# A change to a kernel

A Trainium2 kernel in Tile for eight cores. Each change is traced through the code before it is run; then its result is given, and at the end why.

## The inputs

From the reference program:

~~~python
kernel_name = 'mk_recurrent_d1_jaxref_r4_c8fdad'
~~~

The reference program's inputs, by name, type and shape, before any split over the cores:

~~~text
L0_attn_x: bfloat16 [4, 1024, 256]
L0_attn_w_qkv: bfloat16 [768, 256]
L0_attn_w_out: bfloat16 [256, 256]
L0_ffn_wqkv: bfloat16 [2, 256, 1536]
L0_ffn_q_scale: bfloat16 [2, 64]
L0_ffn_k_scale: bfloat16 [2, 64]
L0_ffn_wo: bfloat16 [2, 512, 256]
L0_ffn_ln_g: bfloat16 [2, 256]
L0_ffn_ln_b: bfloat16 [2, 256]
L0_ffn_w1: bfloat16 [2, 256, 1364]
L0_ffn_b1: bfloat16 [2, 1364]
L0_ffn_w2: bfloat16 [2, 682, 256]
L0_ffn_b2: bfloat16 [2, 256]
~~~

## The kernel

This version passes the check below. Lines that stand in the diff are not repeated here, as marked.

~~~python
import numpy as np
import ml_dtypes
from concourse import mybir
import concourse.bass as bass
BF = mybir.dt.bfloat16
F32 = mybir.dt.float32
H16 = mybir.dt.float16
A = mybir.AluOpType
F = mybir.ActivationFunctionType
NEG = -1e20
HID = 682
CH = [(0, 128), (128, 128), (256, 128), (384, 128), (512, 128), (640, 42)]
def input_shard_spec():
    return {"L0_attn_x": (("core_a", "core_b"), None, None)}
def _pack(c, dt):
    off, o, parts = {}, 0, []
    for k, v in c.items():
        off[k] = (o, v.shape[1])
        parts.append(v)
        o += v.shape[1]
    return np.concatenate(parts, 1).astype(dt), off
def _consts():
    p = np.arange(128)
    col = np.arange(128)
    j = p[:, None]
    i = col[None, :]
    prev = np.where(i <= j, 0.0, NEG)
    own = np.where(i >= j, 0.0, NEG)
    c = {"ident": np.eye(128)}
    perm = np.zeros((128, 256))
    for sw in range(2):
        for hh in range(2):
            for cc in range(4):
                for s in range(2):
                    for f in range(8):
# ... lines 36 to 51 stand in the diff
        w = np.zeros((128, 128))
        for cc in range(4):
            g[32 * cc + 16, 8 * (4 * k + cc) + 7] = 1.0
            b[8 * (4 * k + cc):8 * (4 * k + cc) + 8, 32 * cc:32 * cc + 16] = 1.0
            hl = (cc % 2) * 4 + 2 * (k % 2) + cc // 2
            for d in range(16):
                w[hl * 16 + d, 32 * cc + d] = 1.0
        c[f"gden{k}"] = g
        c[f"gbc{k}"] = b
        if k < 2:
            c[f"wpad{k}"] = w
    for kd in range(2):
        m = np.full((128, 256), -1.0 / 256)
        m[p, kd * 128 + p] += 1.0
        c[f"cen{kd}"] = m
    c["oct"] = (p[:, None] % 8 == np.arange(512)[None, :] // 64) * 1.0
    c["ones256"] = np.full((128, 128), 1.0 / 256)
    late = c
    t = np.arange(-128, 512)
    f = p % 32
    inv = 1.0 / 10000.0 ** (2.0 * f / 64)
    ang = t[None, :] * inv[:, None]
# ... lines 74 to 80 stand in the diff
    def tab(t):
        ang = t[None, :] * inv8[:, None]
        return [np.cos(ang), sg[:, None] * np.sin(ang)]
    gtab, hm, sm = [], [], []
    for h in range(2):
        gtab.append(np.concatenate(tab(np.arange(512)) + tab(np.arange(-512, 0) if h else np.arange(512, 1024)), 1))
        hm.append(np.concatenate([prev if h else np.full((128, 128), NEG), own, prev, own], 1))
        gm = (((p % 32) // 8)[:, None] == np.arange(4)[None, :]) * 1.0
        one = lambda v: np.full((128, 1), v)
        sm.append(np.concatenate([one(float(h)), gm, one(1e-5), one(-30.0), one(15 * np.log(2.0)), one(-15.0),
                                  one(15 * np.log(2.0) + np.log(16.0)), one(0.0), np.zeros((128, 5))], 1))
    bf = ml_dtypes.bfloat16
    return (_pack(early, bf), _pack(late, bf), _pack(tl, np.float16), np.concatenate(gtab, 0).astype(np.float16),
# ... lines 94 to 100 stand in the diff
    tl_d = nc.inline_tensor(tl, name="ctab")
    gt_d = nc.inline_tensor(gtab, name="cgtab")
    hm_d = nc.inline_tensor(hm, name="chmask")
    sm_d = nc.inline_tensor(sm, name="csmall")
    x = ins["L0_attn_x"][0]
    out = outs[0].rearrange("b l d -> (b l) d")
    groups = [list(range(8))]
    from contextlib import ExitStack
    es = ExitStack()
    sb = es.enter_context(tc.sbuf_pool(name="sb", bufs=1))
    wk = es.enter_context(tc.sbuf_pool(name="wk", bufs=2)); w0 = es.enter_context(tc.sbuf_pool(name="w0", bufs=1))
# ... lines 112 to 120 stand in the diff
        return pM.tile(list(shape), dt, name=name, tag="mm")
    S.preload_act_table_set("natural_log_exp_and_others")
    pid = nc.partition_id()
    half = pid % 2
    es.enter_context(nc.allow_non_contiguous_dma("tiny parameter vectors"))
    ld = nc.sync.dma_start
    xt = sb.tile([128, 8, 256], BF, name="xt")
    ld(out=xt[:, 4:8, :], in_=x[bass.ds(half * 512, 512), :].rearrange("(a p) d -> p a d", p=128))
    ld(out=xt[:, 0:4, :], in_=x[bass.ds(512 - half * 512, 512), :].rearrange("(a p) d -> p a d", p=128))
    sm_t = sb.tile([128, 16], F32, name="smt")
    ld(out=sm_t[:], in_=sm_d[bass.ds(half * 128, 128), :])
    ce = sb.tile([128, early.shape[1]], BF, name="ce")
    ld(out=ce[:], in_=early_d[:, :])
    wqkv, wvl, wo, w1, w2 = [], [], [], [], []
    def load_qkv(l):
        t = p4.tile([128, 2, 1024], BF, name=f"wqkr{l}", tag="k4")
        ld(out=t[:], in_=ins["L0_ffn_wqkv"][l].rearrange("(k p) e -> p k e", p=128)[:, :, 0:1024])
        wqkv.append(t)
        t = sb.tile([128, 2, 512], BF, name=f"wv{l}")
        ld(out=t[:], in_=ins["L0_ffn_wqkv"][l].rearrange("(k p) e -> p k e", p=128)[:, :, 1024:1536])
        wvl.append(t)
    def load_ffn(l):
        t = sb.tile([128, 4, 256], BF, name=f"wo{l}")
        ld(out=t[:], in_=ins["L0_ffn_wo"][l].rearrange("(k p) e -> p k e", p=128))
        wo.append(t)
        t = sb.tile([128, 2, 2 * HID], BF, name=f"w1{l}")
        ld(out=t[:], in_=ins["L0_ffn_w1"][l].rearrange("(k p) e -> p k e", p=128))
        w1.append(t)
        t = sb.tile([128, 6, 256], BF, name=f"w2{l}")
        ld(out=t[:, 0:5, :], in_=ins["L0_ffn_w2"][l][0:640].rearrange("(k p) e -> p k e", p=128))
        ld(out=t[0:42, 5, :], in_=ins["L0_ffn_w2"][l][640:682])
        w2.append(t)
    load_qkv(0)
    qs32 = sb.tile([32, 2, 2, 2], BF, name="qs32")
    ld(out=qs32[:, 0], in_=ins["L0_ffn_q_scale"].rearrange("l (s f) -> f l s", f=32))
    ld(out=qs32[:, 1], in_=ins["L0_ffn_k_scale"].rearrange("l (s f) -> f l s", f=32))
    ct = sb.tile([128, tl.shape[1]], H16, name="ct")
    ld(out=ct[:], in_=tl_d[:, :])
# ... lines 159 to 165 stand in the diff
    hm_t = sb.tile([128, 512], BF, name="hmt")
    ld(out=hm_t[:], in_=hm_d[bass.ds(half * 128, 128), :])
    load_ffn(0)
    lgb = sb.tile([128, 2, 2, 2], BF, name="lgb")
    ld(out=lgb[:, 0], in_=ins["L0_ffn_ln_g"].rearrange("l (k p) -> p l k", p=128))
    ld(out=lgb[:, 1], in_=ins["L0_ffn_ln_b"].rearrange("l (k p) -> p l k", p=128))
    b1t = sb.tile([128, 4, 6], BF, name="b1t")
    b1v = ins["L0_ffn_b1"].rearrange("l (a h) -> (l a) h", a=2)
    for a in range(4):
        ld(out=b1t[:, a, 0:5], in_=b1v[a, 0:640].rearrange("(k p) -> p k", p=128))
    ld(out=b1t[0:42, :, 5], in_=b1v[:, 640:682].rearrange("a p -> p a"))
    b2t = sb.tile([128, 2, 2], BF, name="b2t")
    ld(out=b2t[:], in_=ins["L0_ffn_b2"].rearrange("l (k p) -> p l k", p=128))
    load_qkv(1)
    load_ffn(1)
    wos = sb.tile([128, 2, 256], BF, name="wos")
    ld(out=wos[:], in_=ins["L0_attn_w_out"].rearrange("(a p) d -> p a d", p=128))
    b2r = sb.tile([1, 256], BF, name="b2r")
    ld(out=b2r[:], in_=ins["L0_ffn_b2"][1:2, :])
    hflag = sm_t[:, 0:1]
    eps, cg, cln, cl, clk = (sm_t[:, k:k + 1] for k in (5, 6, 7, 8, 9))
    def C(n):
        for tt, of in ((ce, eoff), (cl_t, loff), (ct, toff)):
            if n in of:
                o, w = of[n]
# ... lines 191 to 213 stand in the diff
            V.bn_aggr(mv[:, a, :], st[:, a, :])
        S.activation(rs[:, sl], mv[:, sl, 1], F.Ln, bias=eps)
        S.activation(rs[:, sl], rs[:, sl], F.Exp, scale=-0.5)
        for a in range(4 * hb, 4 * hb + 4):
            V.tensor_scalar(out=xn[:, a, :], in0=xt[:, a, :], scalar1=mv[:, a, 0:1], scalar2=rs[:, a:a + 1],
                            op0=A.subtract, op1=A.mult)
        for kd in range(2):
# ... lines 221 to 258 stand in the diff
            cc.wait_inc(recv, 16, acquire=[ev[:]])
# ... lines 260 to 384 stand in the diff
            for pr in range(4):
# ... lines 386 to 391 stand in the diff
        for o in range(2):
# ... lines 393 to 400 stand in the diff
        lv = w0.tile([128, 512], F32, name="lv", tag="f3")
# ... lines 402 to 540 stand in the diff
    with tc.collective(replica_groups=groups, shared_outs=[e[:] for e in evs], sems=4) as cc:
        for t in range(4):
            p = mm("fp", (128, 256))
            for ci, (c0, cw) in enumerate(CH):
                T.matmul(p[:], ht[0:cw, ci, t * 128:t * 128 + 128], w2[1][0:cw, ci, :], start=(ci == 0), stop=False)
# ... lines 546 to 555 stand in the diff
            cc.wait_inc(cc.sems[t], 16, acquire=[evs[t][:]])
    for t in range(4):
        nc.sync.dma_start(out=ov[t], in_=evs[t][:])
    es.close()
~~~

## The check

Each version is built for the chip and then run in the instruction-level simulator with its race detector on. The run must end, and the outputs must be finite and agree with the reference within bounds. A version can fail by a data race, a semaphore race, a deadlock, NaN or inf, wrong values, a read of memory that it has not written, or a refusal by the build. The simulator fills memory that was never written with NaN and refuses most reads of bytes that still belong to an earlier tile. Tile gives a tile its slot at its first write; tiles of one tag take their slots in the order in which the code first writes them, while other ready work may be reordered; a deadlock over slots is found when the kernel is built.

## Change 1, to the kernel above

~~~diff
--- before.py
+++ after.py
@@ -36,16 +36,12 @@
                         perm[hh * 64 + cc * 16 + s * 8 + f, sw * 128 + hh * 64 + (s ^ sw) * 32 + cc * 8 + f] = 1.0
     c["perm"] = perm
     c["rep"] = (p[:, None] == col[None, :] % 32) * 1.0
-    for hg in range(2):
-        c[f"ssq{hg}"] = (col[None, :] // 16 == 4 * hg + p[:, None] // 32) * 1.0
-        c[f"kone{hg}"] = (np.arange(8)[None, :] == 4 * hg + p[:, None] // 32) * 1.0
-        c[f"bcq{hg}"] = (p[:, None] == 16 * (4 * hg + col[None, :] // 32)) * 1.0
+    for qk in range(2):
+        for hg in range(2):
+            c[f"ssq{qk}{hg}"] = (col[None, :] // 8 == 8 * qk + 4 * hg + p[:, None] // 32) * 1.0
+            c[f"bc{qk}{hg}"] = (p[:, None] == 8 * (8 * qk + 4 * hg + col[None, :] // 32)) * 1.0
     early = c
     c = {"mask": np.concatenate([prev, own, prev, own], 1)}
-    for e in range(2):
-        c[f"den{e}"] = np.broadcast_to((np.arange(32)[None, :] // 16 == e) * 1.0, (128, 32))
-    for q in range(4):
-        c[f"bcd{q}"] = (p[:, None] == 16 * (2 * q + col[None, :] // 64)) * 1.0
     for k in range(4):
         g = np.zeros((128, 135))
         b = np.zeros((128, 128))
@@ -74,7 +70,7 @@
     base = (2.0 * f + 0.4 * 64) / (1.4 * 64)
     sc = base[:, None] ** ((t[None, :] - 192) / 64.0)
     tl = {"lqc": (8.0 * np.cos(ang) * sc)[:, 128:], "lqs": (8.0 * np.sin(ang) * sc)[:, 128:],
-          "lkc": np.cos(ang) / sc / 16.0, "lks": np.sin(ang) / sc / 16.0}
+          "lkc": np.cos(ang) / sc, "lks": np.sin(ang) / sc}
     f8 = p % 8
     inv8 = 1.0 / 10000.0 ** (f8 / 8.0)
     sg = np.where((p // 32) % 2 == 1, 1.0, -1.0)
@@ -94,7 +90,17 @@
             np.concatenate(hm, 0).astype(bf), np.concatenate(sm, 0).astype(np.float32))
 def kernel(tc, ins, outs):
     nc = tc.nc
-    V, S, G, T = nc.vector, nc.scalar, nc.gpsimd, nc.tensor
+    class Ordered:
+        def __init__(self, eng):
+            self.eng = eng
+        def __getattr__(self, name):
+            f = getattr(self.eng, name)
+            def call(*a, **k):
+                r = f(*a, **k)
+                tc.keep_in_program_order(r)
+                return r
+            return call
+    V, S, G, T = Ordered(nc.vector), Ordered(nc.scalar), Ordered(nc.gpsimd), Ordered(nc.tensor)
     (early, eoff), (late, loff), (tl, toff), gtab, hm, sm = _consts()
     early_d = nc.inline_tensor(early, name="cearly")
     late_d = nc.inline_tensor(late, name="clate")
@@ -112,9 +118,7 @@
     pp = es.enter_context(tc.sbuf_pool(name="pp", bufs=4))
     p4 = es.enter_context(tc.sbuf_pool(name="p4", bufs=4))
     gk = es.enter_context(tc.sbuf_pool(name="gk", bufs=2))
-    gp = es.enter_context(tc.sbuf_pool(name="gp", bufs=4))
     pS = es.enter_context(tc.psum_pool(name="pS", bufs=2))
-    pG = es.enter_context(tc.psum_pool(name="pG", bufs=2))
     pA = es.enter_context(tc.psum_pool(name="pA", bufs=1))
     pM = es.enter_context(tc.psum_pool(name="pM", bufs=3))
     def mm(name="mm", shape=(128, 512), dt=F32):
@@ -159,7 +163,7 @@
     wg = ins["L0_attn_w_qkv"]
     wst = p4.tile([128, 6, 256], BF, name="wst", tag="k4")
     ld(out=wst[:], in_=wg.rearrange("(a p) d -> p a d", p=128))
-    gt_t = sb.tile([128, 2048], H16, name="gtt")
+    gt_t = sb.tile([128, 2048], H16, name="gtt", tag="gs")
     ld(out=gt_t[:], in_=gt_d[bass.ds(half * 128, 128), :])
     cl_t = sb.tile([128, late.shape[1]], BF, name="clt")
     ld(out=cl_t[:], in_=late_d[:, :])
@@ -191,23 +195,31 @@
                 return tt[:, o:o + w]
     ident = C("ident")
     wqkp = []
-    def permute_qk(l, eng):
+    def permute_qk(l, engs):
         t = sb.tile([128, 2, 2, 4, 128], BF, name=f"wqkp{l}")
         for qk in range(2):
             for kd in range(2):
                 for s in range(2):
-                    eng.tensor_copy(t[:, kd, qk].rearrange("p (hg s) (c f) -> p s hg c f", s=2, f=32)[:, s],
-                                    wqkv[l][:, kd, qk * 512:qk * 512 + 512].rearrange("p (hg c s f) -> p s hg c f", c=4, s=2, f=32)[:, s])
+                    engs[qk].tensor_copy(t[:, kd, qk].rearrange("p (hg s) (c f) -> p s hg c f", s=2, f=32)[:, s],
+                                         wqkv[l][:, kd, qk * 512:qk * 512 + 512].rearrange("p (hg c s f) -> p s hg c f", c=4, s=2, f=32)[:, s])
         wqkp.append(t)
+    def ecopy(eng, out_, in_):
+        if eng is S:
+            S.activation(out_, in_, F.Copy)
+        else:
+            eng.tensor_copy(out_, in_)
     st = sb.tile([128, 8, 6], F32, name="st")
     mv = sb.tile([128, 8, 2], F32, name="mv")
     rs = sb.tile([128, 8], F32, name="rs")
-    nmr = sb.tile([128, 8], F32, name="nmr")
     xn = p4.tile([128, 8, 256], H16, name="xn", tag="k4")
-    xnT = sb.tile([128, 2, 1024], H16, name="xnT")
+    xnT = sb.tile([128, 2, 1024], H16, name="xnT", tag="xg")
     identh = sb.tile([128, 128], H16, name="identh")
-    V.tensor_copy(identh[:], ident)
-    for hb in (1, 0):
+    vt = sb.tile([128, 5, 8, 66], H16, name="vt")
+    gV = sb.tile([128, 8, 16, 32], H16, name="gV")
+    G.memset(vt[:, :, :, 64:66], 1.0)
+    G.memset(gV[:], 1.0)
+    XF0 = sb.tile([128, 2, 642], H16, name="XF0")
+    def norm_in(hb):
         sl = slice(4 * hb, 4 * hb + 4)
         for a in range(4 * hb, 4 * hb + 4):
             V.bn_stats(st[:, a, :], xt[:, a, :])
@@ -221,38 +233,39 @@
             pt = mm("xtp", (128, 512), H16)
             for a in range(4):
                 T.transpose(pt[:, a * 128:a * 128 + 128], xn[:, 4 * hb + a, kd * 128:kd * 128 + 128], identh[:])
-            V.tensor_copy(xnT[:, kd, 512 * hb:512 * hb + 512], pt[:])
-    XF = sb.tile([128, 2, 642], H16, name="XF0")
-    V.tensor_copy(XF[:, :, 129:641], xnT[:, :, 512:1024])
-    V.tensor_scalar(out=XF[:, :, 0:129], in0=xnT[:, :, 383:512], scalar1=hflag, scalar2=None, op0=A.mult)
-    permute_qk(0, V)
+            ecopy((S, V)[kd], xnT[:, kd, 512 * hb:512 * hb + 512], pt[:])
+            if hb:
+                G.tensor_copy(XF0[:, kd, 129:641], xnT[:, kd, 512:1024])
+            else:
+                V.tensor_scalar(out=XF0[:, kd, 0:129], in0=xnT[:, kd, 383:512], scalar1=hflag, scalar2=None, op0=A.mult)
+    V.tensor_copy(identh[:], ident)
+    norm_in(1)
+    norm_in(0)
+    permute_qk(0, (V, G))
     rp = mm("repp", (128, 8))
     T.matmul(rp[:], C("rep")[0:32], qs32[:].rearrange("p a b c -> p (a b c)"), start=True, stop=True)
     qskf = sb.tile([128, 2, 2, 2], F32, name="qskf")
     V.tensor_copy(qskf[:].rearrange("p a b c -> p (a b c)"), rp[:])
     qskn = sb.tile([128, 2, 2, 2], F32, name="qskn")
     V.tensor_scalar(out=qskn[:], in0=qskf[:], scalar1=-1.0, scalar2=None, op0=A.mult)
-    qtab, ktab = [], []
-    def prep(l):
-        res = []
-        for qk, (cn, sn, w_) in enumerate((("lqc", "lqs", 512), ("lkc", "lks", 640))):
-            tb = sb.tile([128, 4, w_], H16, name=f"tab{l}{qk}", tag=f"tab{qk}")
-            s1, s2, n2 = qskf[:, qk, l, 0:1], qskf[:, qk, l, 1:2], qskn[:, qk, l, 1:2]
-            for k, (src, sc) in enumerate(((cn, s1), (sn, n2), (cn, s2), (sn, s1))):
-                V.tensor_scalar(out=tb[:, k, :], in0=C(src), scalar1=sc, scalar2=None, op0=A.mult)
-            res.append(tb)
-        qtab.append(res[0])
-        ktab.append(res[1])
-    prep(0)
+    tabs_l = {}
+    def prep(l, qk):
+        cn, sn, w_ = (("lqc", "lqs", 512), ("lkc", "lks", 640))[qk]
+        tb = sb.tile([128, 4, w_], H16, name=f"tab{l}{qk}", tag=f"tab{qk}")
+        s1, s2, n2 = qskf[:, qk, l, 0:1], qskf[:, qk, l, 1:2], qskn[:, qk, l, 1:2]
+        for k, (src, sc) in enumerate(((cn, s1), (sn, n2), (cn, s2), (sn, s1))):
+            V.tensor_scalar(out=tb[:, k, :], in0=C(src), scalar1=sc, scalar2=None, op0=A.mult)
+        tabs_l[l, qk] = tb
     lgf = sb.tile([128, 2, 2, 2], F32, name="lgf")
-    G.tensor_copy(lgf[:], lgb[:])
     b2f = sb.tile([128, 2, 2], F32, name="b2f")
-    G.tensor_copy(b2f[:], b2t[:])
     b1f = sb.tile([128, 4, 6], F32, name="b1f")
-    G.tensor_copy(b1f[:, :, 0:5], b1t[:, :, 0:5])
-    G.tensor_copy(b1f[0:42, :, 5:6], b1t[0:42, :, 5:6])
+    def small():
+        G.tensor_copy(lgf[:], lgb[:])
+        G.tensor_copy(b2f[:], b2t[:])
+        G.tensor_copy(b1f[:, :, 0:5], b1t[:, :, 0:5])
+        G.tensor_copy(b1f[0:42, :, 5:6], b1t[0:42, :, 5:6])
     def exchange(src, n, name):
-        ev = p4.tile([128, 8, n], H16, name=f"ev{name}", tag="k4" if n > 64 else f"ev{name}") if n > 64 else sb.tile([128, 8, n], H16, name=f"ev{name}")
+        ev = p4.tile([128, 8, n], H16, name=f"ev{name}", tag="k4") if n > 64 else sb.tile([128, 8, n], H16, name=f"ev{name}")
         with tc.collective(replica_groups=groups, shared_outs=[ev[:]], sems=1) as cc:
             (recv,) = cc.sems
             cc.remote_dma_broadcast_einops(ev[:], src, remote_sem=recv, repeat="R p f -> S p R f")
@@ -260,125 +273,258 @@
         return ev
     vpid = nc.vector.partition_id()
     slot = (vpid // 2) * 2
-    def layer(l, XF):
-        def wcol(kd, base, hg, s):
-            return wqkp[l][:, kd, base // 512, 2 * hg + s, :]
+    gQ = sb.tile([128, 2, 4, 512], H16, name="gQ")
+    gK = sb.tile([128, 2, 1024], H16, name="gK")
+    sS = []
+    gO = sb.tile([128, 4, 512], BF, name="gO")
+    wqT = sb.tile([128, 2, 2, 2, 2, 128], BF, name="wqT")
+    wvT = sb.tile([128, 2, 256], BF, name="wvT")
+    def gproj(th, ch, qk):
+        tabs = [gt_t[:, (2 * (1 - th) + k) * 512:(2 * (1 - th) + k) * 512 + 512] for k in range(2)]
+        ts = []
+        for sw in range(2):
+            p = mm("gp2")
+            for kd in range(2):
+                T.matmul(p[:], wqT[:, kd, qk, ch, sw, :], xnT[:, kd, 512 * th:512 * th + 512], start=(kd == 0), stop=(kd == 1))
+            r = gk.tile([128, 512], H16, name=f"gr{sw}")
+            ecopy(S, r[:], p[:])
+            t = gk.tile([128, 512], H16, name=f"gt{sw}")
+            V.tensor_tensor(out=t[:], in0=r[:], in1=tabs[sw], op=A.mult)
+            ts.append(t)
+        if qk:
+            V.tensor_tensor(out=gK[:, ch, 512 * th:512 * th + 512], in0=ts[0][:], in1=ts[1][:], op=A.add)
+        else:
+            t = gk.tile([128, 512], H16, name="gq", tag="gr0")
+            V.tensor_tensor(out=t[:], in0=ts[0][:], in1=ts[1][:], op=A.add)
+            for c in range(4):
+                V.tensor_scalar(out=gQ[:, ch, c, :], in0=t[:], scalar1=sm_t[:, 1 + c:2 + c], scalar2=None, op0=A.mult)
+    def gval(a):
+        p = mm("gv")
+        for b in range(2):
+            for kd in range(2):
+                T.matmul(p[:, b * 256:b * 256 + 256], xnT[:, kd, (a + b) * 128:(a + b) * 128 + 128], wvT[:, kd, :], start=(kd == 0), stop=(kd == 1))
+        ecopy(S, gV[:, a:a + 2, :, 0:16], p[:].rearrange("p (b h d) -> p b h d", b=2, d=16))
+    def gprep():
+        for kd in range(2):
+            for qk in (1, 0):
+                pt = mm("wqp")
+                for ch in range(2):
+                    T.matmul(pt[:, ch * 256:ch * 256 + 256], wst[:, 2 * qk + ch, kd * 128:kd * 128 + 128], C("perm"), start=True, stop=True)
+                ecopy(S, wqT[:, kd, qk].rearrange("p a b c -> p (a b c)"), pt[:])
+            pt = mm("wvp", (128, 256), BF)
+            for a in range(2):
+                T.transpose(pt[:, a * 128:a * 128 + 128], wst[:, 4 + a, kd * 128:kd * 128 + 128], ident)
+            ecopy(S, wvT[:, kd, :], pt[:])
+    def gstream():
+        units = [(g, m, cc) for g in range(4) for m in (4, 5, 6, 7, 0, 1, 2, 3) for cc in range(2)]
+        av, prev = None, None
+        def finish_unit(av, u, P):
+            g, m, cc = u
+            for hh in range(2):
+                pos = 2 * cc + hh
+                head = (g // 2) * 8 + hh * 4 + 2 * (g % 2) + cc
+                T.matmul(av[32 * pos:32 * pos + 32, :], gV[:, m, head, :], P[:, hh, :], start=(m == 4), stop=(m == 3), tile_position=(0, 32 * pos))
+            if m == 3 and cc == 1:
+                V.tensor_copy(gO[:, g, :], av[:])
+        avs = {}
+        for u in units:
+            g, m, cc = u
+            ch, c = g // 2, 2 * (g % 2) + cc
+            sps = pS.tile([128, 2, 512], F32, name="gSp", tag="S")
+            for hh in range(2):
+                rows = slice(64 * hh, 64 * hh + 64)
+                T.matmul(sps[:, hh, :], gK[rows, ch, m * 128:m * 128 + 128], gQ[rows, ch, c, :], start=True, stop=True)
+            P = pp.tile([128, 2, 512], BF, name="gP", tag="P")
+            S.activation(P[:], sps[:], F.Exp, scale=0.25, bias=cg)
+            if prev is not None:
+                finish_unit(avs[prev[0][0]], *prev)
+            if g not in avs:
+                avs[g] = pA.tile([128, 512], F32, name="gav", tag="gav")
+            prev = (u, P)
+            yield
+        finish_unit(avs[3], *prev)
+        woN = sb.tile([128, 2, 256], BF, name="woN")
+        pt = mm("woT", (128, 2, 256), BF)
+        for ch in range(2):
+            for a in range(2):
+                T.transpose(pt[:, ch, a * 128:a * 128 + 128], wos[:, a, ch * 128:ch * 128 + 128], ident)
+        V.tensor_copy(woN[:], pt[:])
+        woT = sb.tile([128, 4, 256], BF, name="woT")
+        for ch in range(2):
+            pt = mm("woP")
+            for g in range(2):
+                T.matmul(pt[:, g * 256:g * 256 + 256], C(f"wpad{g}"), woN[:, ch, :], start=True, stop=True)
+            V.tensor_copy(woT[:, 2 * ch:2 * ch + 2, :].rearrange("p a b -> p (a b)"), pt[:])
+        yield
+        dn = pA.tile([128, 64], F32, name="gdn", tag="gav")
+        for g in range(4):
+            for j in range(8):
+                T.matmul(dn[:], C(f"gden{g}")[:, 7 - j:135 - j], gO[:, g, 64 * j:64 * j + 64], start=(g == 0 and j == 0), stop=(g == 3 and j == 7))
+        grd = sb.tile([128, 64], F32, name="grd")
+        V.reciprocal(grd[:], dn[:])
+        grb = sb.tile([128, 8, 64], BF, name="grb")
+        V.tensor_tensor(out=grb[:], in0=C("oct").rearrange("p (j t) -> p j t", j=8), in1=grd[:].unsqueeze(1).to_broadcast([128, 8, 64]), op=A.mult)
+        yield
+        gOn = sb.tile([128, 4, 512], H16, name="gOn", tag="xg")
+        for g in range(4):
+            bp = mm("gbp")
+            T.matmul(bp[:], C(f"gbc{g}"), grb[:].rearrange("p j t -> p (j t)"), start=True, stop=True)
+            V.tensor_tensor(out=gOn[:, g, :], in0=gO[:, g, :], in1=bp[:], op=A.mult)
+            if g == 1:
+                yield
+        yield
+        sS.append(sb.tile([128, 4, 256], F32, name="sS", tag="gs"))
+        for t in range(4):
+            p = mm("sp", (128, 256))
+            for g in range(4):
+                T.matmul(p[:], gOn[:, g, t * 128:t * 128 + 128], woT[:, g, :], start=(g == 0), stop=(g == 3))
+            V.tensor_copy(sS[0][:, t, :], p[:])
+            if t % 2:
+                yield
+    stream = gstream()
+    def fill(n):
+        for _ in range(n):
+            next(stream, None)
+    def layer(l, XF, plan):
+        def wcol(qk, hg, s):
+            return lambda kd: wqkp[l][:, kd, qk, 2 * hg + s, :]
+        e1 = S if l == 0 else V
         qr = w0.tile([128, 4, 512], H16, name="qr", tag="tA")
         kr = w0.tile([128, 4, 640], H16, name="kr", tag="tB")
-        vt = w0.tile([128, 5, 512], H16, name="vt")
-        for ci in range(4):
-            hg, s = ci // 2, ci % 2
-            p = mm("qp")
-            for kd in range(2):
-                T.matmul(p[:], wcol(kd, 0, hg, s), XF[:, kd, 129 - kd:641 - kd], start=(kd == 0), stop=(kd == 1))
-            nc.any.tensor_copy(qr[:, ci, :], p[:])
-        for ci in range(4):
-            hg, s = ci // 2, ci % 2
-            p = mm("kp")
-            for kd in range(2):
-                T.matmul(p[:], wcol(kd, 512, hg, s), XF[:, kd, 129 - kd:641 - kd], start=(kd == 0), stop=(kd == 1))
-            nc.any.tensor_copy(kr[:, ci, 128:640], p[:])
+        q2 = w0.tile([128, 4, 512], BF, name="q2", tag="tC")
+        k2 = w0.tile([128, 4, 640], BF, name="k2", tag="tE")
+        for qk in (1, 0):
+            for ci in range(4):
+                p = mm("qp")
+                w = wcol(qk, ci // 2, ci % 2)
+                for kd in range(2):
+                    T.matmul(p[:], w(kd), XF[:, kd, 129 - kd:641 - kd], start=(kd == 0), stop=(kd == 1))
+                if qk:
+                    ecopy(S if ci % 2 else V, kr[:, ci, 128:640], p[:])
+                    G.tensor_tensor(out=k2[:, ci, 128:640], in0=kr[:, ci, 128:640], in1=kr[:, ci, 128:640], op=A.mult)
+                else:
+                    ecopy(S if ci % 2 else V, qr[:, ci, :], p[:])
+                    V.tensor_tensor(out=q2[:, ci, :], in0=qr[:, ci, :], in1=qr[:, ci, :], op=A.mult)
+                if ci % 2:
+                    fill(plan.get("proj", 0))
+        if l == 0:
+            norm_in_rest()
         ph = mm("khp")
         for ci in range(4):
-            hg, s = ci // 2, ci % 2
+            w = wcol(1, ci // 2, ci % 2)
             for kd in range(2):
-                T.matmul(ph[:, ci * 128:ci * 128 + 128], wcol(kd, 512, hg, s), XF[:, kd, 1 - kd:129 - kd], start=(kd == 0), stop=(kd == 1))
-        V.tensor_copy(kr[:, :, 0:128], ph[:].rearrange("p (c t) -> p c t", c=4))
-        q2 = w0.tile([128, 4, 512], BF, name="q2", tag="tC")
-        k2 = w0.tile([128, 4, 640], BF, name="k2", tag="tE")
+                T.matmul(ph[:, ci * 128:ci * 128 + 128], w(kd), XF[:, kd, 1 - kd:129 - kd], start=(kd == 0), stop=(kd == 1))
+        ecopy(S, kr[:, :, 0:128], ph[:].rearrange("p (c t) -> p c t", c=4))
+        V.tensor_tensor(out=k2[:, :, 0:128], in0=kr[:, :, 0:128], in1=kr[:, :, 0:128], op=A.mult)
+        sq = w0.tile([128, 640], F32, name="sq", tag="f3")
+        rq = w0.tile([128, 640], H16, name="rq")
+        sp = mm("ssqp")
+        for n, (qk, ci) in enumerate([(1, c) for c in range(4)] + [(0, c) for c in range(4)]):
+            T.matmul(sp[:], C(f"ssq{qk}{ci // 2}"), k2[:, ci, 128:640] if qk else q2[:, ci, :], start=(n == 0), stop=(n == 7))
+        V.tensor_scalar(out=sq[:, 128:640], in0=sp[:], scalar1=1e-24, scalar2=None, op0=A.max)
+        sp2 = mm("ssqh", (128, 128))
         for ci in range(4):
-            G.tensor_tensor(out=q2[:, ci, :], in0=qr[:, ci, :], in1=qr[:, ci, :], op=A.mult)
-        for ci in range(4):
-            G.tensor_tensor(out=k2[:, ci, :], in0=kr[:, ci, :], in1=kr[:, ci, :], op=A.mult)
-        sp = mm("ssqp")
-        for ci in range(4):
-            T.matmul(sp[:], C(f"ssq{ci // 2}"), q2[:, ci, :], start=(ci == 0), stop=(ci == 3))
-        sq = w0.tile([128, 512], F32, name="sq", tag="f3")
-        V.tensor_scalar(out=sq[:], in0=sp[:], scalar1=1e-24, scalar2=None, op0=A.max)
+            T.matmul(sp2[:], C(f"ssq1{ci // 2}"), k2[:, ci, 0:128], start=(ci == 0), stop=(ci == 3))
+        V.tensor_scalar(out=sq[:, 0:128], in0=sp2[:], scalar1=1e-24, scalar2=None, op0=A.max)
         S.activation(sq[:], sq[:], F.Ln, scale=2.0 ** 30)
-        rq = w0.tile([128, 512], H16, name="rq")
         S.activation(rq[:], sq[:], F.Exp, scale=-0.5, bias=cln)
-        kp = mm("kssp", (128, 40))
         for b in range(5):
-            for ci in range(4):
-                T.matmul(kp[:, b * 8:b * 8 + 8], k2[:, ci, b * 128:b * 128 + 128], C(f"kone{ci // 2}"), start=(ci == 0), stop=(ci == 3))
-        rk = w0.tile([128, 40], F32, name="rk")
-        V.tensor_scalar(out=rk[:], in0=kp[:], scalar1=1e-24, scalar2=None, op0=A.max)
-        S.activation(rk[:], rk[:], F.Ln, scale=2.0 ** 30)
-        S.activation(rk[:], rk[:], F.Exp, scale=-0.5, bias=clk)
-        Q = w0.tile([128, 4, 512], H16, name="Q")
-        K = w0.tile([128, 4, 640], H16, name="K")
-        for hg in range(2):
+            p = mm("vp")
+            for kd in range(2):
+                T.matmul(p[:], XF[:, kd, 1 - kd + 128 * b:129 - kd + 128 * b], wvl[l][:, kd, :], start=(kd == 0), stop=(kd == 1))
+            ecopy(S if b % 2 == 0 or l == 0 else V, vt[:, b, :, 0:64], p[:].rearrange("p (h d) -> p h d", d=64))
+            if b % 2:
+                fill(plan.get("norm", 0))
+        if l == 0:
+            prep(0, 1)
+            prep(0, 0)
+        Q = w0.tile([128, 4, 512], H16, name="Q", tag="tQ")
+        K = w0.tile([128, 4, 640], H16, name="K", tag="tK")
+        def rope(hg):
+            kn = wk.tile([128, 2, 640], H16, name="kn")
+            qn = wk.tile([128, 2, 512], H16, name="qn")
+            bk = mm("rkb")
+            T.matmul(bk[:], C(f"bc1{hg}"), rq[:, 128:640], start=True, stop=True)
+            bh = mm("rkh", (128, 128))
+            T.matmul(bh[:], C(f"bc1{hg}"), rq[:, 0:128], start=True, stop=True)
+            for s in range(2):
+                V.tensor_tensor(out=kn[:, s, 128:640], in0=kr[:, 2 * hg + s, 128:640], in1=bk[:], op=A.mult)
+            V.tensor_tensor(out=kn[:, :, 0:128], in0=kr[:, 2 * hg:2 * hg + 2, 0:128], in1=bh[:].unsqueeze(1).to_broadcast([128, 2, 128]), op=A.mult)
+            bp = mm("rqb")
+            T.matmul(bp[:], C(f"bc0{hg}"), rq[:, 128:640], start=True, stop=True)
             for s in range(2):
                 t1 = wk.tile([128, 640], H16, name="t3")
                 t2 = wk.tile([128, 640], H16, name="t4")
-                V.tensor_tensor(out=t1[:], in0=kr[:, 2 * hg + s, :], in1=ktab[l][:, 2 * s, :], op=A.mult)
-                V.tensor_tensor(out=t2[:], in0=kr[:, 2 * hg + 1 - s, :], in1=ktab[l][:, 2 * s + 1, :], op=A.mult)
+                V.tensor_tensor(out=t1[:], in0=kn[:, s, :], in1=tabs_l[l, 1][:, 2 * s, :], op=A.mult)
+                V.tensor_tensor(out=t2[:], in0=kn[:, 1 - s, :], in1=tabs_l[l, 1][:, 2 * s + 1, :], op=A.mult)
                 G.tensor_tensor(out=K[:, 2 * hg + s, :], in0=t1[:], in1=t2[:], op=A.add)
-            bp = mm("rqb")
-            T.matmul(bp[:], C(f"bcq{hg}"), rq[:], start=True, stop=True)
-            qn = wk.tile([128, 2, 512], H16, name="qn")
             for s in range(2):
                 V.tensor_tensor(out=qn[:, s, :], in0=qr[:, 2 * hg + s, :], in1=bp[:], op=A.mult)
             for s in range(2):
                 t1 = wk.tile([128, 512], H16, name="t1")
                 t2 = wk.tile([128, 512], H16, name="t2")
-                V.tensor_tensor(out=t1[:], in0=qn[:, s, :], in1=qtab[l][:, 2 * s, :], op=A.mult)
-                V.tensor_tensor(out=t2[:], in0=qn[:, 1 - s, :], in1=qtab[l][:, 2 * s + 1, :], op=A.mult)
+                V.tensor_tensor(out=t1[:], in0=qn[:, s, :], in1=tabs_l[l, 0][:, 2 * s, :], op=A.mult)
+                V.tensor_tensor(out=t2[:], in0=qn[:, 1 - s, :], in1=tabs_l[l, 0][:, 2 * s + 1, :], op=A.mult)
                 V.tensor_tensor(out=Q[:, 2 * hg + s, :], in0=t1[:], in1=t2[:], op=A.add)
-        for b in range(5):
-            p = mm("vp")
-            for kd in range(2):
-                T.matmul(p[:], XF[:, kd, 1 - kd + 128 * b:129 - kd + 128 * b], wvl[l][:, kd, :], start=(kd == 0), stop=(kd == 1))
-            nc.any.tensor_copy(vt[:, b, :], p[:])
-        O = w0.tile([128, 4, 512], BF, name="O", tag="tC")
-        dn = mm("dn")
-        for pr in range(4):
-            av = mm("av")
-            for qh in range(2):
-                Ps = []
-                sps = []
-                for e in range(2):
-                    sp = pS.tile([128, 4, 128], F32, name="Sp", tag="S")
-                    T.matmul(sp[:].rearrange("p a b -> p (a b)"), ident, hm_t[:] if qh == 0 else C("mask"), start=True, stop=False)
-                    sps.append(sp)
-                segs = ((2 * qh, 0, 1, 0), (2 * qh + 1, 1, 2, 0), (2 * qh + 2, 3, 1, 1))
-                for s in range(2):
-                    for si, (kb, o, n, c0) in enumerate(segs):
-                        for e in range(2):
-                            h = 2 * pr + e
-                            hg, c = h // 4, h % 4
-                            rows = slice(32 * c, 32 * c + 32)
-                            q0 = 256 * qh + 128 * c0
-                            T.matmul(sps[e][:, o:o + n, :], K[rows, 2 * hg + s, kb * 128:kb * 128 + 128],
-                                     Q[rows, 2 * hg + s, q0:q0 + 128 * n], start=False, stop=(s == 1 and si == 2))
-                for e in range(2):
-                    h = 2 * pr + e
-                    P = pp.tile([128, 4, 128], BF, name="P", tag="P")
-                    for kb, o, n, c0 in segs:
-                        S.activation(P[:, o:o + n, :], sps[e][:, o:o + n, :], F.Exp, scale=rk[:, kb * 8 + h:kb * 8 + h + 1], bias=cl)
-                    Ps.append(P)
-                cs = 256 * qh
-                order = (segs[1], segs[0], segs[2])
-                for si, (kb, o, n, c0) in enumerate(order):
-                    c1 = cs + 128 * c0
+        On = w0.tile([128, 4, 512], H16, name="On", tag="tC")
+        rdl = sb.tile([128, 8, 4], F32, name=f"rdl{l}")
+        ots = {}
+        def scores(pr, qh):
+            sp = pS.tile([128, 2, 4, 128], F32, name="Sp", tag="S")
+            for e in range(2):
+                T.matmul(sp[:, e].rearrange("p a b -> p (a b)"), ident, hm_t[:] if qh == 0 else C("mask"), start=True, stop=False)
+            segs = ((2 * qh, 0, 1, 0), (2 * qh + 1, 1, 2, 0), (2 * qh + 2, 3, 1, 1))
+            for s in range(2):
+                for si, (kb, o, n, c0) in enumerate(segs):
                     for e in range(2):
                         h = 2 * pr + e
-                        T.matmul(av[64 * e:64 * e + 64, c1:c1 + 128 * n], vt[:, kb, 64 * h:64 * h + 64], Ps[e][:, o:o + n, :],
-                                 start=(si == 0), stop=(si == 2))
-                    for e in range(2):
-                        T.matmul(dn[32 * pr:32 * pr + 32, c1:c1 + 128 * n], C(f"den{e}"), Ps[e][:, o:o + n, :],
-                                 start=(si == 0 and e == 0), stop=(si == 2 and e == 1), tile_position=(0, 32 * pr))
-            nc.any.tensor_copy(O[:, pr, :], av[:])
-        rd = w0.tile([128, 512], F32, name="rd", tag="f3")
-        rdb = w0.tile([128, 512], BF, name="rdb")
-        S.activation(rd[:], dn[:], F.Ln)
-        S.activation(rdb[:], rd[:], F.Exp, scale=-1.0)
-        On = w0.tile([128, 4, 512], H16, name="On", tag="tA")
-        for pr in range(4):
-            bp = mm("rdp")
-            T.matmul(bp[:], C(f"bcd{pr}"), rdb[:], start=True, stop=True)
-            V.tensor_tensor(out=On[:, pr, :], in0=O[:, pr, :], in1=bp[:], op=A.mult)
+                        hg, c = h // 4, h % 4
+                        rows = slice(32 * c, 32 * c + 32)
+                        q0 = 256 * qh + 128 * c0
+                        T.matmul(sp[:, e, o:o + n, :], K[rows, 2 * hg + s, kb * 128:kb * 128 + 128],
+                                 Q[rows, 2 * hg + s, q0:q0 + 128 * n], start=False, stop=(s == 1 and si == 2))
+            P = pp.tile([128, 2, 4, 128], BF, name="P", tag="P")
+            S.activation(P[:], sp[:], F.Exp, bias=cl)
+            return P
+        def values(pr, qh, P):
+            ot = mm("ot", (128, 2, 2, 65))
+            for e in range(2):
+                h = 2 * pr + e
+                for qb in range(2):
+                    for i in range(2):
+                        T.matmul(ot[:, qb, e, :], P[:, e, 2 * qb + i, :], vt[:, 2 * qh + qb + i, h, 0:65], start=(i == 0), stop=(i == 1))
+            rd = rdl[:, 2 * pr + qh, :].rearrange("p (a b) -> p a b", a=2)
+            V.reciprocal(rd, ot[:, :, :, 64])
+            on = wk.tile([128, 2, 2, 64], H16, name="on")
+            V.tensor_tensor(out=on[:], in0=ot[:, :, :, 0:64], in1=rd.unsqueeze(3).to_broadcast([128, 2, 2, 64]), op=A.mult)
+            return on
+        def turn(pr, qh, on):
+            if qh == 0:
+                ots[pr] = mm("oT", (128, 512), H16)
+            for qb in range(2):
+                T.transpose(ots[pr][:, (2 * qh + qb) * 128:(2 * qh + qb) * 128 + 128], on[:, qb].rearrange("p a b -> p (a b)"), identh[:])
+            if qh == 1:
+                V.tensor_copy(On[:, pr, :], ots[pr][:])
+        rope(0)
+        fill(plan.get("rope", 0))
+        steps = [(pr, qh) for pr in range(4) for qh in range(2)]
+        pend = []
+        for i in range(len(steps) + 2):
+            if i < len(steps):
+                P = scores(*steps[i])
+            if 0 <= i - 1 < len(steps):
+                pend.append(values(*steps[i - 1], Pp))
+            if 0 <= i - 2 < len(steps):
+                turn(*steps[i - 2], pend[i - 2])
+            Pp = P
+            if i == 1:
+                rope(1)
+            fill(plan.get("att", 0))
+            if i == 5 and l == 0:
+                permute_qk(1, (G, G))
+                prep(1, 1)
+                prep(1, 0)
+                small()
         XA = w0.tile([128, 2, 514], H16, name="XA")
         for o in (1, 0):
             p = mm("wop")
@@ -386,6 +532,7 @@
                 T.matmul(p[:], wo[l][:, pr, o * 128:o * 128 + 128], On[:, pr, :], start=(pr == 0), stop=(pr == 3))
             V.tensor_tensor(out=XA[:, o, 1:513], in0=p[:], in1=XF[:, o, 129:641], op=A.add)
         ev = exchange(XA[:, 1, 505:513], 8, f"a{l}")
+        fill(plan.get("xa", 0))
         V.tensor_scalar(out=XA[:, 1, 0:1], in0=ev[:, bass.ds(slot, 1), 7], scalar1=hflag, scalar2=None, op0=A.mult)
         hc = w0.tile([128, 2, 512], H16, name="hc")
         h2 = w0.tile([128, 2, 512], BF, name="h2", tag="tE")
@@ -393,8 +540,8 @@
             p = mm("cp")
             for kd in range(2):
                 T.matmul(p[:], C(f"cen{kd}")[:, o * 128:o * 128 + 128], XA[:, kd, 1 - kd:513 - kd], start=(kd == 0), stop=(kd == 1))
-            V.tensor_copy(hc[:, o, :], p[:])
-            S.activation(h2[:, o, :], p[:], F.Square)
+            ecopy(S, hc[:, o, :], p[:])
+            V.tensor_tensor(out=h2[:, o, :], in0=hc[:, o, :], in1=hc[:, o, :], op=A.mult)
         p = mm("varp")
         for o in range(2):
             T.matmul(p[:], C("ones256"), h2[:, o, :], start=(o == 0), stop=(o == 1))
@@ -402,139 +549,63 @@
         rst = w0.tile([128, 512], H16, name="rst")
         S.activation(lv[:], p[:], F.Ln, bias=eps)
         S.activation(rst[:], lv[:], F.Exp, scale=-0.5)
-        hn = w0.tile([128, 2, 512], H16, name="hn")
+        fill(plan.get("ln", 0))
+        hn = w0.tile([128, 2, 512], H16, name="hn", tag="tQ")
         for o in range(2):
             V.tensor_tensor(out=hn[:, o, :], in0=hc[:, o, :], in1=rst[:], op=A.mult)
             V.tensor_scalar(out=hn[:, o, :], in0=hn[:, o, :], scalar1=lgf[:, 0, l, o:o + 1], scalar2=lgf[:, 1, l, o:o + 1],
                             op0=A.mult, op1=A.add)
         ht = w0.tile([128, 6, 512], BF, name="ht", tag="tB")
+        gl = w0.tile([128, 6, 512], BF, name="gl", tag="tK")
+        for c2 in range(3):
+            pg = pS.tile([128, 2, 512], F32, name="pg", tag="S")
+            for k in range(2):
+                ci = 2 * c2 + k
+                c0, cw = CH[ci]
+                for kd in range(2):
+                    T.matmul(pg[0:cw, k, :], w1[l][:, kd, HID + c0:HID + c0 + cw], hn[:, kd, :], start=(kd == 0), stop=(kd == 1))
+                S.activation(gl[0:cw, ci, :], pg[0:cw, k, :], F.Gelu, bias=b1f[0:cw, 2 * l + 1, ci:ci + 1])
+        S.preload_act_table_set("natural_log_exp_and_others")
         for ci, (c0, cw) in enumerate(CH):
-            pg = mm("gp")
-            for kd in range(2):
-                T.matmul(pg[0:cw], w1[l][:, kd, HID + c0:HID + c0 + cw], hn[:, kd, :], start=(kd == 0), stop=(kd == 1))
-            gl = wk.tile([128, 512], BF, name="gl")
-            S.activation(gl[0:cw], pg[0:cw], F.Gelu, bias=b1f[0:cw, 2 * l + 1, ci:ci + 1])
             pa = mm("ap")
             for kd in range(2):
                 T.matmul(pa[0:cw], w1[l][:, kd, c0:c0 + cw], hn[:, kd, :], start=(kd == 0), stop=(kd == 1))
-            V.scalar_tensor_tensor(out=ht[0:cw, ci, :], in0=pa[0:cw], scalar=b1f[0:cw, 2 * l, ci:ci + 1], in1=gl[0:cw],
+            V.scalar_tensor_tensor(out=ht[0:cw, ci, :], in0=pa[0:cw], scalar=b1f[0:cw, 2 * l, ci:ci + 1], in1=gl[0:cw, ci, :],
                                    op0=A.add, op1=A.mult)
+            if ci % 2:
+                fill(plan.get("ffn", 0))
         if l == 1:
             return XA, ht
-        S.preload_act_table_set("natural_log_exp_and_others")
         XN = sb.tile([128, 2, 642], H16, name="XF1")
         for o in range(2):
             p = mm("w2p")
             for ci, (c0, cw) in enumerate(CH):
                 T.matmul(p[:], w2[l][0:cw, ci, o * 128:o * 128 + 128], ht[0:cw, ci, :], start=(ci == 0), stop=(ci == 5))
             V.scalar_tensor_tensor(out=XN[:, o, 129:641], in0=p[:], scalar=b2f[:, l, o:o + 1], in1=XA[:, o, 1:513], op0=A.add, op1=A.add)
+            fill(plan.get("w2", 0))
         xs = sb.tile([128, 2, 129], H16, name="xs")
         V.tensor_copy(xs[:], XN[:, :, 512:641])
         ev = exchange(xs[:].rearrange("p a b -> p (a b)"), 258, "x")
         V.tensor_scalar(out=XN[:, :, 0:129], in0=ev[:, bass.ds(slot, 1), :].rearrange("p o (a b) -> p (o a) b", a=2), scalar1=hflag, scalar2=None, op0=A.mult)
         return XN
-    X1 = layer(0, XF)
-    permute_qk(1, G)
-    prep(1)
-    XA, ht = layer(1, X1)
-    def gm(name, shape=(128, 512), dt=F32):
-        return pG.tile(list(shape), dt, name=name, tag="G")
-    wqT = sb.tile([128, 2, 2, 2, 2, 128], BF, name="wqT")
-    wvT = sb.tile([128, 2, 256], BF, name="wvT")
-    for kd in range(2):
-        for qk in (1, 0):
-            pt = gm("wqp")
-            for ch in range(2):
-                T.matmul(pt[:, ch * 256:ch * 256 + 256], wst[:, 2 * qk + ch, kd * 128:kd * 128 + 128], C("perm"), start=True, stop=True)
-            V.tensor_copy(wqT[:, kd, qk].rearrange("p a b c -> p (a b c)"), pt[:])
-        pt = gm("wvp", (128, 256), BF)
-        for a in range(2):
-            T.transpose(pt[:, a * 128:a * 128 + 128], wst[:, 4 + a, kd * 128:kd * 128 + 128], ident)
-        V.tensor_copy(wvT[:, kd, :], pt[:])
-    gQ = sb.tile([128, 2, 4, 512], H16, name="gQ")
-    gK = sb.tile([128, 2, 1024], H16, name="gK")
-    gV = sb.tile([128, 8, 16, 32], H16, name="gV")
-    G.memset(gV[:], 1.0)
-    for th in (1, 0):
-        tabs = [gt_t[:, (2 * (1 - th) + k) * 512:(2 * (1 - th) + k) * 512 + 512] for k in range(2)]
+    def norm_in_rest():
+        gprep()
         for ch in range(2):
-            for qk in ((1, 0) if th else (1,)):
-                ts = []
-                for sw in range(2):
-                    p = gm("gp2")
-                    for kd in range(2):
-                        T.matmul(p[:], wqT[:, kd, qk, ch, sw, :], xnT[:, kd, 512 * th:512 * th + 512], start=(kd == 0), stop=(kd == 1))
-                    t = gk.tile([128, 512], H16, name=f"gt{sw}")
-                    V.tensor_tensor(out=t[:], in0=p[:], in1=tabs[sw], op=A.mult)
-                    ts.append(t)
-                if qk:
-                    V.tensor_tensor(out=gK[:, ch, 512 * th:512 * th + 512], in0=ts[0][:], in1=ts[1][:], op=A.add)
-                else:
-                    t = gk.tile([128, 512], H16, name="gq", tag="gt0")
-                    V.tensor_tensor(out=t[:], in0=ts[0][:], in1=ts[1][:], op=A.add)
-                    for c in range(4):
-                        V.tensor_scalar(out=gQ[:, ch, c, :], in0=t[:], scalar1=sm_t[:, 1 + c:2 + c], scalar2=None, op0=A.mult)
-        for a in range(4 * th, 4 * th + 4, 2):
-            p = gm("gv")
-            for b in range(2):
-                for kd in range(2):
-                    T.matmul(p[:, b * 256:b * 256 + 256], xnT[:, kd, (a + b) * 128:(a + b) * 128 + 128], wvT[:, kd, :], start=(kd == 0), stop=(kd == 1))
-            V.tensor_copy(gV[:, a:a + 2, :, 0:16], p[:].rearrange("p (b h d) -> p b h d", b=2, d=16))
-    gO = sb.tile([128, 4, 512], BF, name="gO")
-    for g in range(4):
-        ch = g // 2
-        av = pA.tile([128, 512], F32, name="gav", tag="gav")
-        for mi, m in enumerate((4, 5, 6, 7, 0, 1, 2, 3)):
-            Ps = []
-            for cc in range(2):
-                c = 2 * (g % 2) + cc
-                sps = [gm("gSp") for _ in range(2)]
-                for hh in range(2):
-                    rows = slice(64 * hh, 64 * hh + 64)
-                    T.matmul(sps[hh][:], gK[rows, ch, m * 128:m * 128 + 128], gQ[rows, ch, c, :], start=True, stop=True)
-                for hh in range(2):
-                    P = gp.tile([128, 512], BF, name="gP", tag="gP")
-                    S.activation(P[:], sps[hh][:], F.Exp, scale=0.25, bias=cg)
-                    Ps.append(P)
-            for cc in range(2):
-                for hh in range(2):
-                    pos = 2 * cc + hh
-                    head = ch * 8 + hh * 4 + 2 * (g % 2) + cc
-                    T.matmul(av[32 * pos:32 * pos + 32, :], gV[:, m, head, :], Ps[pos][:], start=(mi == 0), stop=(mi == 7), tile_position=(0, 32 * pos))
-        V.tensor_copy(gO[:, g, :], av[:])
-    woN = sb.tile([128, 2, 256], BF, name="woN")
-    pt = gm("woT", (128, 2, 256), BF)
-    for ch in range(2):
-        for a in range(2):
-            T.transpose(pt[:, ch, a * 128:a * 128 + 128], wos[:, a, ch * 128:ch * 128 + 128], ident)
-    V.tensor_copy(woN[:], pt[:])
-    woT = sb.tile([128, 4, 256], BF, name="woT")
-    for ch in range(2):
-        pt = gm("woP")
-        for g in range(2):
-            T.matmul(pt[:, g * 256:g * 256 + 256], C(f"wpad{g}"), woN[:, ch, :], start=True, stop=True)
-        V.tensor_copy(woT[:, 2 * ch:2 * ch + 2, :].rearrange("p a b -> p (a b)"), pt[:])
-    dn = pA.tile([128, 64], F32, name="gdn", tag="gav")
-    for g in range(4):
-        for j in range(8):
-            T.matmul(dn[:], C(f"gden{g}")[:, 7 - j:135 - j], gO[:, g, 64 * j:64 * j + 64], start=(g == 0 and j == 0), stop=(g == 3 and j == 7))
-    grd = sb.tile([128, 64], F32, name="grd")
-    V.reciprocal(grd[:], dn[:])
-    grb = sb.tile([128, 8, 64], BF, name="grb")
-    V.tensor_tensor(out=grb[:], in0=C("oct").rearrange("p (j t) -> p j t", j=8), in1=grd[:].unsqueeze(1).to_broadcast([128, 8, 64]), op=A.mult)
-    gOn = sb.tile([128, 4, 512], H16, name="gOn")
-    for g in range(4):
-        bp = gm("gbp")
-        T.matmul(bp[:], C(f"gbc{g}"), grb[:].rearrange("p j t -> p (j t)"), start=True, stop=True)
-        V.tensor_tensor(out=gOn[:, g, :], in0=gO[:, g, :], in1=bp[:], op=A.mult)
-    sS = sb.tile([128, 4, 256], F32, name="sS")
-    for t in range(4):
-        p = gm("sp", (128, 256))
-        for g in range(4):
-            T.matmul(p[:], gOn[:, g, t * 128:t * 128 + 128], woT[:, g, :], start=(g == 0), stop=(g == 3))
-        V.tensor_copy(sS[:, t, :], p[:])
+            for qk in (1, 0):
+                gproj(1, ch, qk)
+            if ch == 0:
+                for a in (4, 6):
+                    gval(a)
+        for ch in range(2):
+            gproj(0, ch, 1)
+        for a in (0, 2):
+            gval(a)
+    X1 = layer(0, XF0, {"norm": 1, "rope": 4, "att": 1, "xa": 3, "ln": 1, "ffn": 2, "w2": 1})
+    XA, ht = layer(1, X1, {"proj": 1, "norm": 1, "rope": 4, "att": 1, "xa": 3, "ln": 1, "ffn": 2})
+    for _ in stream:
+        pass
     ones1 = sb.tile([1, 128], BF, name="ones1")
-    V.memset(ones1[:], 1.0)
+    G.memset(ones1[:], 1.0)
     fin = sb.tile([128, 4, 256], BF, name="fin")
     evs = [p4.tile([128, 8, 256], BF, name=f"every{t}", tag="k4") for t in range(4)]
     ov = out.rearrange("(r t p) d -> t p r d", r=8, t=4)
@@ -546,10 +617,10 @@
             T.matmul(p[:], ones1[:], b2r[:], start=False, stop=False)
             for o in range(2):
                 T.matmul(p[:, o * 128:o * 128 + 128], XA[:, o, 1 + t * 128:129 + t * 128], identh[:], start=False, stop=(o == 1))
-            gs = wk.tile([128, 256], F32, name="gs", tag="gl")
+            gs = wk.tile([128, 256], F32, name="gs", tag="t1")
             S.activation(gs[:], p[:], F.Silu)
             pr_ = wk.tile([128, 256], F32, name="pr_", tag="t2")
-            V.tensor_tensor(out=pr_[:], in0=gs[:], in1=sS[:, t, :], op=A.mult)
+            V.tensor_tensor(out=pr_[:], in0=gs[:], in1=sS[0][:, t, :], op=A.mult)
             V.tensor_tensor(out=fin[:, t, :], in0=pr_[:], in1=xt[:, 4 + t, :], op=A.add)
             cc.remote_dma_broadcast_einops(evs[t][:], fin[:, t, :], remote_sem=cc.sems[t], repeat="R p f -> S p R f")
         for t in range(4):
~~~

### Trace

1. Hunks in order.
 - Constants: `ssq{qk}{hg}` and `bc{qk}{hg}` replace `ssq`, `kone`, `bcq`; `den` and `bcd` go.
 - `lkc`/`lks` lose the division by 16.
 - `Ordered` wraps V, S, G, T.
 - Pools `gp` and `pG` go; `gt_t` takes tag "gs".
 - `permute_qk` takes two engines; `ecopy`, `vt`, `gV`, `XF0` and `norm_in` are added; `xnT` takes tag "xg".
 - `prep` is split by qk; `small()` is delayed; the global attention becomes `gproj`, `gval`, `gprep` and the generator `gstream`.
 - `layer`: `q2`/`k2`, joint `sq`/`rq` [128, 640], `rope`, `scores`, `values`, `turn`, and fills.
 - After attention: `h2` on V; `gl` [128, 6, 512] in tag tK; gate PSUM `pg` in tag S; tail uses `sS[0]`.

2. PSUM banks. Tag S holds [128, 2, 512] F32, 4096 bytes or two banks, with bufs=2: four banks. `pA` has one, `pM` three. The total is 8. Each matmul names one `hh`, `e` or `k` half, so one bank. `ot` is 2·2·65 = 260 fp32, 1040 bytes. Its groups run one after another: `start=(i == 0), stop=(i == 1)`, so a later clear meets only finished groups. This closes.

3. Could program order plus slots deadlock? The tile `ots[pr]` is first written at i = 2pr+2 and copied at i = 2pr+3. Between them comes at most one `ot`, and `fill` uses S and P tiles for its 64 units. Layer 0 consumes 2+4+10+3+1+6+2 = 28 units; layer 1 up to `att` adds 4+2+4+10 = 20, giving 48. So the late mm users of the stream never meet a held `ots`. For "gav", `finish_unit` of the last unit of g precedes `avs[g]` of the next. For "k4", the first writes are wqkr0, wst, wqkr1, xn, then evx, then four `every` tiles; all earlier readers sit in code before the tail collective. No cycle shows.

4. Reused tags. "xg": `gOn` follows `gproj`/`gval`, the last readers of `xnT`. "gs": `sS` follows the last `gt_t` read in `gproj`. "tC": `On` is written after the `ssq` matmuls read `q2`. "tK": `gl` comes after the scores read K. "tab0"/"tab1": `prep(1, ...)` runs at i = 5, after `rope(1)` at i = 1. These close by code order and slot release.

5. Index check of `values`. Segments put key block 2qh at column block 0, 2qh+1 at 1 and 2, 2qh+2 at 3. `P[:, e, 2 * qb + i, :]` with `vt[:, 2 * qh + qb + i, ...]` gives (0, 2qh), (1, 2qh+1), (2, 2qh+1), (3, 2qh+2). They agree. Column 64 of `vt` was set by `G.memset(vt[:, :, :, 64:66], 1.0)`, so the sum is present. After transposition, rows are 64e+d, the layout `wo[l]` takes at `pr`.

6. Engine legality. GpSimd operands (`k2`, `kr`, `XF0`, `xnT`, weights, biases) are all SBUF. Each new V op takes at most one PSUM tensor: `in1=bk[:]`, `in1=bh[:]`, `in0=ot`. The Trainium skill states that GpSimd cannot touch PSUM and that a VectorE op may take one PSUM tensor; both hold. The body of `keep_in_program_order` is not printed, so nothing is rested on it.

7. Normalization, main columns. `ssq{qk}{hg}` maps the q heads to rows 0 to 63 (col//8 = 0..7) and the k heads to rows 64 to 127. All eight matmuls accumulate in `sp`, so each row of columns 128:640 holds a real sum of squares. `rq` there is s^-0.5: cln is 15 ln 2 and the Ln scale 2^30 cancels. The old factor 16 in `clk` and the /16 in `lkc` vanish together. The scaling agrees.

8. Normalization, halo columns. `sp2` takes only `C(f"ssq1{ci // 2}")`. For qk=1 the mask needs col//8 = 8+4hg+p//32, at least 8, so columns 0 to 63 are all zero. Rows 0 to 63 of `sp2` are therefore exactly 0 on every core. What does `rq[0:64, 0:128]` become?
 - `V.tensor_scalar(out=sq[:, 0:128], in0=sp2[:], scalar1=1e-24, ... op0=A.max)` gives 1e-24.
 - Ln of 2^30 · 1e-24 is 20.79 − 55.26 = −34.47.
 - `S.activation(rq[:], sq[:], F.Exp, scale=-0.5, bias=cln)` gives exp(17.23 + 10.40) = exp(27.63), about 1e12.
 - `rq = w0.tile([128, 640], H16, ...)` is float16, whose largest finite value is 65504. The stored value is inf.

9. Does anything read those rows? `T.matmul(bh[:], C(f"bc1{hg}"), rq[:, 0:128], ...)` contracts over all 128 partitions. `bc1{hg}` has its ones at partitions 64 and above and zeros at 0 to 63. The product 0 · inf is NaN, so every element of `bh` is NaN, on all eight cores.

10. Is a second path into the same fault present? On cores with half = 0, `XF0[:, kd, 0:129]` is multiplied by `hflag` = 0. The halo of `kr` is then zero, `k2` is zero, and rows 64 to 127 of `rq[:, 0:128]` overflow too. `kn` would be NaN even with a narrower contraction. The version before kept `rk` in F32, where 1e12·16 is finite, and had no halo columns in `rq`.

11. Does the NaN reach an output? `kn[:, :, 0:128] = kr · bh` is NaN, so t1, t2 and `K[:, :, 0:128]` are NaN. `scores(pr, 0)` uses kb = 0 in segment 0. The mask is added by an identity matmul, and −1e20 + NaN stays NaN. `P`, `ot`, `on`, `On` and `XA` follow. The mask cannot drop it. The Trainium skill does not say that an fp32-to-fp16 write of ScalarE clamps; a clamp to 65504 would make both products zero, and this is the one escape.

12. Remaining places. `lgf`, `b1f` and `b2f` are written by `small()` at i = 5 of layer 0, before the first read in the norm and feed-forward. `rdl{l}` is written by `reciprocal` before its read. `gl` rows 0 to 41 of ci = 5 are written before the same rows are read. `sS[0]` exists, since `for _ in stream` exhausts the generator first. SBUF is not totalled here.

13. Weighing: the float16 overflow of `rq` in the halo columns is certain on every core and every schedule, and it turns into NaN at the `bh` matmul in layer 0. No earlier failure was found in the slots, banks or orders. The forecast is NaN in layer 0, with a saturating cast as the only visible way past it.

Verdict before the run: it produces NaN or inf (chance of passing: 14 in 100).

### Result

The version produced NaN or inf.

~~~text
concourse.bass_interp.WorkerFailure: Worker process crashed during simulation: 1 (exit code 1), 2 (exit code 1), 3 (exit code 1), 4 (exit code 1), 5 (exit code 1), 6 (exit code 1), 7 (exit code 1), 8 (exit code 1)
Worker 1 raised bass_rust.NonfiniteError: rq_483 has 16384 nonfinite elements, 100%
(The other workers' errors are in this exception's `raised`, and on stderr.)
~~~

## Trying a fix

Steps 8 and 10 found it. The 16384 elements of `rq_483` are the 128 by 128 halo `rq[:, 0:128]`; 100% fits `hflag` 0, where all rows overflow. A repair that keeps `rq` in float16 must bound it below 65504 in both floors, since the main columns share the slip.

~~~diff
--- before.py
+++ after.py
@@ -422,9 +422,9 @@
         for n, (qk, ci) in enumerate([(1, c) for c in range(4)] + [(0, c) for c in range(4)]):
             T.matmul(sp[:], C(f"ssq{qk}{ci // 2}"), k2[:, ci, 128:640] if qk else q2[:, ci, :], start=(n == 0), stop=(n == 7))
-        V.tensor_scalar(out=sq[:, 128:640], in0=sp[:], scalar1=1e-24, scalar2=None, op0=A.max)
+        V.tensor_scalar(out=sq[:, 128:640], in0=sp[:], scalar1=1e-9, scalar2=None, op0=A.max)
         sp2 = mm("ssqh", (128, 128))
         for ci in range(4):
             T.matmul(sp2[:], C(f"ssq1{ci // 2}"), k2[:, ci, 0:128], start=(ci == 0), stop=(ci == 3))
-        V.tensor_scalar(out=sq[:, 0:128], in0=sp2[:], scalar1=1e-24, scalar2=None, op0=A.max)
+        V.tensor_scalar(out=sq[:, 0:128], in0=sp2[:], scalar1=1e-9, scalar2=None, op0=A.max)
         S.activation(sq[:], sq[:], F.Ln, scale=2.0 ** 30)
         S.activation(rq[:], sq[:], F.Exp, scale=-0.5, bias=cln)
~~~

With the floor at 1e-9, `rq` is at most about 31623, which float16 holds. Zero weights and zero halo keys then give zeros, and the mask drops those keys. Real heads should have sums of squares far above 1e-9, so values should not move. No space or order changes. The risk is a second fault that the first one hid in the large rewrite, in slots, semaphores or values. Chance of passing: 72 in 100.

The patched version passed the check.

The run confirms that the floors of 1e-9 keep `rq` finite and that no further fault shows in the check; the patched version was not run on a chip. The patch cures the fault and keeps the joint float16 `rq`. It gives up exact unit scaling for a head whose sum of squares lies below 1e-9. The patch was not run without the hunk for columns 128:640, so the need for that hunk is not proven. By step 7 those columns hold real sums of squares, so the claim that a repair must change both floors goes too far.

## Why change 1 failed

The deciding rule is the range of float16, which ends at 65504: a value stored there has to stay within it, and here only the floor in front of the reciprocal root bounds the value. It comes from the dtype `H16` in the code, and the message bears it out.

Before the change `rq` was `H16` too, but it covered the query columns only, and its `ssq` masks filled all 128 rows with sums of squares. The halo's key factor was `rk`, in F32.

On a chip the printed code would likely do harm too: unless the write clamps there, the inf in `rq` becomes NaN in `bh` by step 9 and reaches the output by step 11, so it is not only the checker that objects.

The trace in hindsight. The forecast was right, and steps 8 and 10 decided it. Without step 10's zero halo only rows 0 to 63, half of the slice, would be nonfinite. The result settles step 11's doubt for the simulator: the write did not clamp to 65504. The run stopped at `rq`, so the NaN in `bh` and its path to the output were not run. Step 10's second path is gone in the patched version, where `rq` stays finite. Step 6 left `keep_in_program_order` open and step 12 the SBUF total; the patched version's pass closes both for the check.

To carry over. When a reciprocal root behind a floor such as 1e-24 moves into a float16 tile, evaluate it at the floor, for rows the mask never fills and for a halo multiplied by a zero flag.
